# A change to a kernel

A Trainium2 kernel in Tile for eight cores. Each change is traced through the code before it is run; then its result is given, and at the end why.

## The inputs

From the reference program:

~~~python
kernel_name = 'mk_flamingo_gated_d1_seqx_r4_3c7e83'
~~~

The reference program's inputs, by name, type and shape, before any split over the cores:

~~~text
x: bfloat16 [16, 512, 256]
ctx_1024: bfloat16 [16, 1601, 256]
g_xattn: bfloat16 [1]
g_ffn: bfloat16 [1]
L0_xattn_Wq: bfloat16 [256, 256]
L0_xattn_bq: bfloat16 [256]
L0_xattn_Wk: bfloat16 [256, 256]
L0_xattn_bk: bfloat16 [256]
L0_xattn_Wv: bfloat16 [256, 256]
L0_xattn_bv: bfloat16 [256]
L0_xattn_Wo: bfloat16 [256, 256]
L0_xattn_bo: bfloat16 [256]
L0_ffn_gw1: bfloat16 [64, 256]
L0_ffn_gb1: bfloat16 [64]
L0_ffn_gw2: bfloat16 [8, 64]
L0_ffn_gb2: bfloat16 [8]
L0_ffn_qWm: bfloat16 [256, 256]
L0_ffn_qU: bfloat16 [8, 256, 16]
L0_ffn_qS: bfloat16 [8, 16]
L0_ffn_qV: bfloat16 [8, 16, 256]
L0_ffn_qb: bfloat16 [256]
L0_ffn_kWm: bfloat16 [256, 256]
L0_ffn_kU: bfloat16 [8, 256, 16]
L0_ffn_kS: bfloat16 [8, 16]
L0_ffn_kV: bfloat16 [8, 16, 256]
L0_ffn_kb: bfloat16 [256]
L0_ffn_vWm: bfloat16 [256, 256]
L0_ffn_vU: bfloat16 [8, 256, 16]
L0_ffn_vS: bfloat16 [8, 16]
L0_ffn_vV: bfloat16 [8, 16, 256]
L0_ffn_vb: bfloat16 [256]
L0_ffn_oWm: bfloat16 [256, 256]
L0_ffn_oU: bfloat16 [8, 256, 16]
L0_ffn_oS: bfloat16 [8, 16]
L0_ffn_oV: bfloat16 [8, 16, 256]
L0_ffn_ob: bfloat16 [256]
~~~

## The kernel

This version passes the check below.

~~~python
import numpy as np
import concourse.tile as tile
import concourse.bass as bass
from concourse import mybir
F32 = mybir.dt.float32
BF = mybir.dt.bfloat16
ALU = mybir.AluOpType
ACTF = mybir.ActivationFunctionType
ET = mybir.EngineType
RC_MAX = 2.0 ** 60
RC_MIN = 2.0 ** -100
C, T, S, H, D = 256, 512, 1601, 16, 16
E, R = 8, 16
def input_shard_spec():
    ax = ("core_a", "core_b", "hbm")
    return {"x": (ax, None, None), "ctx_1024": (ax, None, None)}
class Clock:
    def __init__(self):
        self.pe = self.dve = self.ready = 0.0
        self.fresh = True
        self.cols = 0
class Dve:
    def __init__(self, eng, clk):
        self._e, self._c = eng, clk
    def __getattr__(self, name):
        f = getattr(self._e, name)
        def call(*a, **k):
            out = a[0] if a else k["out"]
            src = a[1] if len(a) > 1 else k.get("in_", k.get("in0"))
            n = 1
            for d in (src if name in ("max", "bn_stats", "bn_aggr") else out).shape[1:]:
                n *= d
            rate = 0.55 if getattr(src, "dtype", None) == BF and out.dtype == BF else 1.04
            c = self._c
            if c.fresh:
                c.dve = max(c.dve, c.pe + 0.15)
                c.fresh = False
            c.dve += 0.1 + rate * n / 1000
            return f(*a, **k)
        return call
class Pe:
    def __init__(self, eng, clk):
        self._e, self._c = eng, clk
    def _add(self, out):
        n = 1
        for d in out.shape[1:]:
            n *= d
        self._c.pe += max(n, 64) / 1950 + 0.01
        self._c.cols += n
        self._c.fresh = True
    def matmul(self, out, lhsT, rhs, **k):
        if lhsT.shape[0] > 64 and lhsT.shape[1] > 32:
            self._add(out)
        return self._e.matmul(out, lhsT=lhsT, rhs=rhs, **k)
    def transpose(self, out, in_, ident):
        self._add(out)
        return self._e.transpose(out, in_, ident)
class Fill:
    def __init__(self):
        self.q = []
        self.urgent = []
        self.done = set()
        self.steps = 0
    def add(self, gen):
        self.q.append(gen)
    def step(self):
        while self.q:
            try:
                tok = next(self.q[0])
                if tok is not None:
                    self.done.add(tok)
                self.steps += 1
                return True
            except StopIteration:
                self.q.pop(0)
        return False
    def ustep(self):
        while self.urgent:
            try:
                tok = next(self.urgent[0])
                if tok is not None:
                    self.done.add(tok)
                return True
            except StopIteration:
                self.urgent.pop(0)
        return False
    def ensure(self, tok):
        while tok not in self.done:
            if not self.ustep() and not self.step():
                raise RuntimeError(f"no work left that makes {tok}")
    def drain(self):
        while self.step():
            pass
def kernel(tc, ins, outs):
    nc = tc.nc
    out = outs[0]
    clk = Clock()
    V = Dve(nc.vector, clk)
    P = Pe(nc.tensor, clk)
    pools = []
    def pool(name, bufs, space=None):
        cm = tc.tile_pool(name=name, bufs=bufs, space=space) if space else tc.tile_pool(name=name, bufs=bufs)
        p = cm.__enter__()
        pools.append(cm)
        return p
    const = pool("const", 1)
    big = pool("big", 1)
    work = pool("work", 2)
    small = pool("small", 2)
    pp = pool("pp", 4)
    ps_s = pool("ps_s", 2, bass.MemoryType.PSUM)
    ps_av = pool("ps_av", 1, bass.MemoryType.PSUM)
    ps_m = pool("ps_m", 1, bass.MemoryType.PSUM)
    def ld(eng, shape, src, name, dt=BF):
        t = const.tile(shape, dt, name=name)
        eng.dma_start(out=t[:], in_=src)
        return t
    x_sb = [big.tile([128, 4, C], BF, name=f"x{b}") for b in range(2)]
    ctx_sb = [big.tile([128, 13, C], BF, name=f"ctx{b}") for b in range(2)]
    def load_x(b, eng):
        eng.dma_start(out=x_sb[b][:], in_=ins["x"][b, :, :].rearrange("(m p) c -> p m c", p=128))
    def load_ctx(b, c0, c1, eng):
        if c1 <= 12:
            eng.dma_start(out=ctx_sb[b][:, c0:c1, :],
                          in_=ins["ctx_1024"][b, c0 * 128:c1 * 128, :].rearrange("(k p) c -> p k c", p=128))
        else:
            eng.dma_start(out=ctx_sb[b][0:65, 12, :], in_=ins["ctx_1024"][b, 1536:1601, :])
    def wload(name, eng):
        return ld(eng, [128, 2, C], ins[name][:, :].rearrange("(t p) c -> p t c", p=128), name)
    def colload(name, eng):
        return ld(eng, [128, 2], ins[name][:].rearrange("(t p) -> p t", p=128), name)
    def bcast(name, n, eng):
        return ld(eng, [128, n], ins[name][:][None, :].to_broadcast([128, n]), name)
    ident = const.tile([128, 128], BF, name="ident")
    nc.gpsimd.memset(ident[:], 0.0)
    nc.gpsimd.affine_select(out=ident[:], in_=ident[:], compare_op=ALU.not_equal, fill=1.0, base=0,
                            pattern=[[-1, 128]], channel_multiplier=1)
    epst = const.tile([128, 1], F32, name="epst")
    nc.gpsimd.memset(epst[:], 1e-5)
    tab = np.zeros((128, 2 + 8 + 8 + 4 + 8), np.float32)
    pidx = np.arange(128)
    tab[:, 0] = (pidx % 32) < 16
    tab[:, 1] = (pidx % 32) >= 16
    tab[pidx, 2 + pidx // 16] = 1.0
    tab[:, 10:18] = np.arange(8)[None, :]
    tab[pidx, 18 + pidx // 32] = 1.0
    for i in range(8):
        tab[i % 4, 22 + i] = 1.0
    tabd = nc.inline_tensor(tab, name="ctab")
    load_x(0, nc.sync)
    Wq = wload("L0_xattn_Wq", nc.scalar)
    load_ctx(0, 0, 4, nc.sync)
    Wk = wload("L0_xattn_Wk", nc.scalar)
    ctab = ld(nc.sync, [128, 30], tabd[:, :], "ctab_sb", F32)
    bq = colload("L0_xattn_bq", nc.sync)
    Wv = wload("L0_xattn_Wv", nc.scalar)
    bvb = bcast("L0_xattn_bv", C, nc.sync)
    parm = ctab[:, 0:2]
    emask = ctab[:, 2:10]
    iota8 = ctab[:, 10:18]
    rowg = ctab[:, 18:22]
    headrow = ctab[0:32, 22:30]
    load_ctx(0, 4, 8, nc.sync)
    load_ctx(0, 8, 12, nc.sync)
    load_ctx(0, 12, 13, nc.sync)
    ones1 = const.tile([128, 1], F32, name="ones1")
    identf = const.tile([128, 128], F32, name="identf")
    etile = const.tile([128, 1], F32, name="etile")
    mhalf = const.tile([128, 4], F32, name="mhalf")
    kTs, vas = [], []
    for b in range(2):
        kTs.append(big.tile([128, 2, 1664], BF, name=f"kT{b}"))
        vas.append(big.tile([128, 13, 8, 4, 16], BF, name=f"va{b}"))
    fkTs = [big.tile([128, 2, T], BF, name=f"fkT{b}") for b in range(2)]
    fvas = [big.tile([128, 4, 8, 4, 16], BF, name=f"fva{b}") for b in range(2)]
    nc.gpsimd.memset(vas[0][:, 0:4, :, 1:3, :], 1.0)
    nc.gpsimd.memset(vas[0][:, 4:13, :, 1:3, :], 1.0)
    kdiag = [big.tile([128, 2, 32], BF, name=f"kdiag{b}") for b in range(2)]
    vdiag = [big.tile([32, 2, 8, 2, 16], BF, name=f"vdiag{b}") for b in range(2)]
    vl = big.tile([32, 8, 4, 16], BF, name="vl")
    for b in range(2):
        nc.gpsimd.memset(kdiag[b][:], 0.0)
    nc.gpsimd.memset(vl[:, :, 1:3, :], 1.0)
    load_x(1, nc.sync)
    for c0 in (0, 4, 8, 12):
        load_ctx(1, c0, min(c0 + 4, 12) if c0 < 12 else 13, nc.sync)
    Wo = wload("L0_xattn_Wo", nc.sync)
    gx = bcast("g_xattn", 1, nc.sync)
    gf = bcast("g_ffn", 1, nc.sync)
    nc.gpsimd.memset(vas[1][:, :, :, 1:3, :], 1.0)
    nc.gpsimd.memset(ones1[:], 1.0)
    nc.gpsimd.tensor_copy(identf[:], ident[:])
    nc.gpsimd.memset(etile[:], 2.718281828459045)
    nc.gpsimd.memset(mhalf[:], -0.5)
    for b in range(2):
        nc.gpsimd.memset(fvas[b][:, :, :, 1:3, :], 1.0)
    fw = {}
    fb = {}
    for p in "qkvo":
        fw[p + "Wm"] = wload(f"L0_ffn_{p}Wm", nc.sync)
        fw[p + "V"] = ld(nc.sync, [128, C], ins[f"L0_ffn_{p}V"][:, :, :].rearrange("e r d -> (e r) d"), p + "V")
        u = const.tile([128, 2, E, R], BF, name=p + "U")
        for t in range(2):
            nc.sync.dma_start(out=u[:, t, :, :], in_=ins[f"L0_ffn_{p}U"][:, t * 128:(t + 1) * 128, :].rearrange("e p r -> p e r"))
        fw[p + "U"] = u
        fw[p + "S"] = ld(nc.sync, [128, 1], ins[f"L0_ffn_{p}S"][:, :].rearrange("e r -> (e r)")[:, None], p + "S")
    fb["q"] = colload("L0_ffn_qb", nc.sync)
    fb["v"] = bcast("L0_ffn_vb", C, nc.sync)
    gw1 = ld(nc.sync, [64, C], ins["L0_ffn_gw1"][:, :], "gw1")
    gw2 = ld(nc.sync, [8, 64], ins["L0_ffn_gw2"][:, :], "gw2")
    gb1 = ld(nc.sync, [64, 1], ins["L0_ffn_gb1"][:][:, None], "gb1")
    gb2b = bcast("L0_ffn_gb2", 8, nc.sync)
    banks = [ps_av.tile([128, T], F32, name="bank0"), ps_m.tile([128, T], F32, name="bank1")]
    cur = [0]
    def psm(shape, dt, name):
        b = banks[1 - cur[0]][:]
        if dt == BF:
            b = b.bitcast(BF)
        n = int(np.prod(shape[1:]))
        v = b[0:shape[0], 0:n]
        if len(shape) == 3:
            v = v.rearrange("p (a c) -> p a c", a=shape[1])
        elif len(shape) == 4:
            v = v.rearrange("p (a b c) -> p a b c", a=shape[1], b=shape[2])
        return v
    man = tc.manual_schedule(engines={ET.PE, ET.Activation, ET.DVE})
    man.__enter__()
    nc.scalar.preload_act_table_set("natural_log_exp_and_others")
    def evac(dst, src, act):
        if act:
            nc.scalar.activation(dst, src, ACTF.Copy)
        else:
            V.tensor_copy(dst, src)
    def wtrans(W, pt):
        for it in range(2):
            for ot in range(2):
                P.transpose(pt[:, it, ot * 128:(ot + 1) * 128], W[:, ot, it * 128:(it + 1) * 128], ident[:])
    def masked_wo(pt, bias_name, pl, name):
        w = pl.tile([128, 2, 2, C], BF, name=name)
        for t in range(2):
            for par in range(2):
                V.tensor_scalar(w[:, t, par, :], pt(t), parm[:, par:par + 1], None, op0=ALU.mult)
        nc.sync.dma_start(out=w[0:1, 0, 1, :], in_=ins[bias_name][:][None, :])
        return w
    def ln_stats(src, st, mv, ms):
        for m in ms:
            V.bn_stats(st[:, m, :], src[:, m, :])
        for m in ms:
            V.bn_aggr(mv[:, m, :], st[:, m, :])
    def ln_rstd(mv, rstd):
        nc.scalar.activation(rstd[:], mv[:, :, 1], ACTF.Ln, bias=epst[:], scale=1.0)
        nc.scalar.activation(rstd[:], rstd[:], ACTF.Exp, scale=-0.5)
    def ln_rstd_pool(mv, rstd):
        V.tensor_scalar(rstd[:], mv[:, :, 1], 1e-5, None, op0=ALU.add)
        clk.dve += 1.3
        nc.gpsimd.tensor_tensor(rstd[:], rstd[:], mhalf[:], op=ALU.pow)
    def ln_apply(xn, src, mv, rstd, m):
        V.tensor_scalar(xn[:, m, :], src[:, m, :], mv[:, m, 0:1], rstd[:, m:m + 1], op0=ALU.subtract, op1=ALU.mult)
    def xn_trans(xn, pt, ms):
        for m in ms:
            for ct in range(2):
                P.transpose(pt[:, ct, m * 128:(m + 1) * 128], xn[:, m, ct * 128:(ct + 1) * 128], ident[:])
    def proj_mm(p, WT, t, rhs, c0, n):
        for ct in range(2):
            P.matmul(p, lhsT=WT[:, ct, t * 128:(t + 1) * 128], rhs=rhs[:, ct, c0:c0 + n], start=ct == 0, stop=ct == 1)
    def q_evac(qm, p, bias, t, par):
        V.tensor_scalar(qm[:, t, par, :], p, bias[:, t:t + 1], parm[:, par:par + 1], op0=ALU.add, op1=ALU.mult)
    def v_mm(p, srcT, WT, kt, n):
        for ct in range(2):
            P.matmul(p, lhsT=srcT[:, ct, kt * 128:kt * 128 + n], rhs=WT[:, ct, :], start=ct == 0, stop=ct == 1)
    def v_evac(va, kt, p, bias, n):
        V.tensor_tensor(va[:n, kt, :, 0:4:3, :], p.rearrange("p (i a d) -> p i a d", a=2, d=16),
                                bias[:n].rearrange("p (i a d) -> p i a d", a=2, d=16), op=ALU.add)
    def new_ln(tagp):
        st = small.tile([128, 4, 6], F32, name=f"st{tagp}", tag="st")
        mv = small.tile([128, 4, 2], F32, name=f"mv{tagp}", tag="mv")
        rstd = small.tile([128, 4], F32, name=f"rstd{tagp}", tag="rstd")
        xn = work.tile([128, 4, C], BF, name=f"xn{tagp}", tag="xn", bufs=1)
        xnT = work.tile([128, 2, T], BF, name=f"xnT{tagp}", tag="xnT")
        return st, mv, rstd, xn, xnT
    def new_qm(tagp):
        return work.tile([128, 2, 2, T], BF, name=f"qm{tagp}", tag="qm")
    WT = {k: const.tile([128, 2, C], BF, name=f"{k}T") for k in ("Wq", "Wk", "Wv")}
    wz = const.tile([128, T], BF, name="wz")
    bqf = const.tile([128, 2], F32, name="bqf")
    qms = {}
    ctxT = [work.tile([128, 2, 1664], BF, name=f"ctxT{b}", tag="ctxT", bufs=1) for b in range(1)]
    def kw(kt):
        return 65 if kt == 12 else 128
    def ctx_trans(b, c0, pt):
        for kt in range(c0, min(c0 + 4, 13)):
            n = kw(kt)
            for ct in range(2):
                P.transpose(pt[:, ct, (kt - c0) * 128:(kt - c0) * 128 + n], ctx_sb[b][:n, kt, ct * 128:(ct + 1) * 128], ident[:n, :n])
    def ctx_trans_evac(b, c0, pt, dst, act=False):
        w = sum(kw(kt) for kt in range(c0, min(c0 + 4, 13)))
        evac(dst[:, :, c0 * 128:c0 * 128 + w], pt[:, :, :w], act)
        return w
    sA = ps_s.tile([128, 3, T], F32, name="sA", tag="s")
    sB = ps_s.tile([128, 3, T], F32, name="sB", tag="s")
    sAb = [sA[:, i, :].bitcast(BF) for i in range(3)]
    sBb = [sB[:, i, :].bitcast(BF) for i in range(3)]
    w3 = [a[:, 0:512].rearrange("p (t c) -> p t c", t=2) for a in sAb]
    qm0 = new_qm("c0")
    qms[("c", 0)] = qm0
    st0, mv0, rstd0, xn0, xnT0 = new_ln("c0")
    ctxT0 = ctxT[0]
    pxT = sBb[0].rearrange("p (t c) -> p t c", t=2)
    pcT = psm([128, 2, T], BF, "pcT")
    def warm(n):
        for _ in range(n):
            nc.tensor.matmul(sB[:, 2, :], lhsT=wz[:, 0:128], rhs=wz[:], start=True, stop=True)
    nc.vector.memset(wz[:], 1.0)
    warm(7)
    ln_stats(x_sb[0], st0, mv0, range(4))
    ln_rstd(mv0, rstd0)
    wtrans(Wq, w3[0])
    evac(WT["Wq"][:], w3[0], True)
    warm(2)
    ctx_trans(0, 0, pcT)
    evac(ctxT0[:, :, 0:512], pcT[:], True)
    wtrans(Wk, w3[1])
    evac(WT["Wk"][:], w3[1], True)
    warm(4)
    for m in range(4):
        ln_apply(xn0, x_sb[0], mv0, rstd0, m)
    xn_trans(xn0, pxT, range(4))
    V.tensor_copy(bqf[:], bq[:])
    evac(xnT0[:], pxT[:], False)
    pk = banks[0][:]
    proj_mm(pk[:], WT["Wk"], 0, ctxT0, 0, 512)
    evac(kTs[0][:, 0, 0:512], pk[:], True)
    pcT1 = psm([128, 2, T], BF, "pcT1")
    ctx_trans(0, 4, pcT1)
    evac(ctxT0[:, :, 512:1024], pcT1[:], True)
    proj_mm(sB[:, 1, :], WT["Wq"], 0, xnT0, 0, T)
    q_evac(qm0, sB[:, 1, :], bqf, 0, 0)
    wtrans(Wv, w3[2])
    evac(WT["Wv"][:], w3[2], False)
    pk1 = psm([128, T], F32, "pk1")
    proj_mm(pk1[:], WT["Wk"], 0, ctxT0, 512, 512)
    evac(kTs[0][:, 0, 512:1024], pk1[:], True)
    F = Fill()
    def k_step(WTk, srcT, kT, t, c0, w):
        p = psm([128, T], F32, "kp")
        hs = [(h, min(256, w - h)) for h in range(0, w, 256)]
        for h, n in hs:
            proj_mm(p[:, h:h + n], WTk, t, srcT, c0 + h, n)
        for h, n in hs:
            V.tensor_copy(kT[:, t, c0 + h:c0 + h + n], p[:, h:h + n])
    def v_step(WTv, srcT, va, bias, kts, nw):
        p = psm([128, 2, C], F32, "vp")
        for i, kt in enumerate(kts):
            v_mm(p[:nw(kt), i, :], srcT, WTv, kt, nw(kt))
        for i, kt in enumerate(kts):
            v_evac(va, kt, p[:nw(kt), i, :], bias, nw(kt))
    def t_part(b, cT, c0):
        pt = psm([128, 2, T], BF, "ctp")
        ctx_trans(b, c0, pt)
        w = sum(kw(kt) for kt in range(c0, min(c0 + 4, 13)))
        for h in range(0, w, 256):
            n = min(256, w - h)
            V.tensor_copy(cT[:, :, c0 * 128 + h:c0 * 128 + h + n], pt[:, :, h:h + n])
    def k_part(b, cT, c0, t):
        k_step(WT["Wk"], cT, kTs[b], t, c0 * 128, sum(kw(kt) for kt in range(c0, min(c0 + 4, 13))))
        F.done.add(("k", b, t, c0 // 4))
        if c0 == 12:
            V.tensor_tensor(kdiag[b][:, t, 0:4], kTs[b][:, t, 1600:1601].to_broadcast([128, 4]), rowg, op=ALU.mult)
    def v_part(b, cT, k0):
        if k0 == 12:
            p = psm([128, 2, C], F32, "vp12")
            for o, src, n in ((p[0:64, 0, :], cT, 64), (p[64:128, 0, :], cT, 64), (p[0:32, 1, :], cT, 1)):
                for ct in range(2):
                    lh = src[:, ct, 1536:1600] if n == 64 else src[:, ct, 1600:1601].to_broadcast([128, 32])
                    P.matmul(o, lhsT=lh, rhs=WT["Wv"][:, ct, :], start=ct == 0, stop=ct == 1)
            v_evac(vas[b], 12, p[:, 0, :], bvb, 128)
            V.tensor_tensor(vl[:, :, 0:4:3, :], p[0:32, 1, :].rearrange("p (i a d) -> p i a d", a=2, d=16),
                            bvb[0:32].rearrange("p (i a d) -> p i a d", a=2, d=16), op=ALU.add)
            for par in range(2):
                V.tensor_tensor(vdiag[b][:, par, :, :, :].rearrange("p i a d -> p i (a d)"),
                                vl[:, :, 2 * par:2 * par + 2, :].rearrange("p i a d -> p i (a d)"),
                                headrow[:, :, None].to_broadcast([32, 8, 32]), op=ALU.mult)
            F.done.add(("v", b, 12))
            return
        kts = range(k0, min(k0 + 2, 13))
        v_step(WT["Wv"], cT, vas[b], bvb, kts, kw)
        for kt in kts:
            F.done.add(("v", b, kt))
    def chunk_gen(b, cT, c0):
        t_part(b, cT, c0)
        yield
        for t in range(2):
            k_part(b, cT, c0, t)
            yield
        for k0 in range(c0, min(c0 + 4, 13), 2):
            v_part(b, cT, k0)
            yield
    def prep_c0():
        F.done.add(("k", 0, 0, 1))
        plan = ["v0", "v2", "t8", "v4", "k8", "v6", "t12", "v8", "k12", "q", "v10", "v12"]
        for p in plan:
            n = int(p[1:] or 0)
            if p[0] == "v":
                v_part(0, ctxT0, n)
            elif p[0] == "t":
                t_part(0, ctxT0, n)
            elif p[0] == "k":
                k_part(0, ctxT0, n, 0)
            else:
                q_evac_step(0, 1)
                F.done.add(("q", "c", 0, 0, 1))
            yield
        for c0 in (0, 4, 8, 12):
            k_part(0, ctxT0, c0, 1)
            yield
        q_step(qm0, xnT0, WT["Wq"], bqf, 1)
        for par in range(2):
            F.done.add(("q", "c", 0, 1, par))
        yield
    def q_evac_step(t, par):
        p = psm([128, T], F32, "qp")
        proj_mm(p[:], WT["Wq"], t, xnT0, 0, T)
        q_evac(qm0, p[:], bqf, t, par)
    def q_step(qm, xnT, WTq, bias, t):
        p = psm([128, T], F32, "qp")
        q = work.tile([128, T], BF, name="qraw", tag="qraw")
        for h in (0, 256):
            proj_mm(p[:, h:h + 256], WTq, t, xnT, h, 256)
        for h in (0, 256):
            V.tensor_scalar(q[:, h:h + 256], p[:, h:h + 256], bias[:, t:t + 1], None, op0=ALU.add)
        for par in range(2):
            V.tensor_scalar(qm[:, t, par, :], q[:], parm[:, par:par + 1], None, op0=ALU.mult)
    def ln_gen(src, L):
        st, mv, rstd, xn, xnT = L
        for m in range(4):
            ln_stats(src, st, mv, [m])
            yield
        ln_rstd_pool(mv, rstd)
        yield
        for m in range(0, 4, 2):
            ln_apply(xn, src, mv, rstd, m)
            ln_apply(xn, src, mv, rstd, m + 1)
            yield
        pt = psm([128, 2, T], BF, "xnTp")
        xn_trans(xn, pt, range(4))
        evac(xnT[:], pt[:], False)
        yield
    def prep_c1():
        L = new_ln("c1")
        yield from ln_gen(x_sb[1], L)
        qm = new_qm("c1")
        qms[("c", 1)] = qm
        for t in range(2):
            q_step(qm, L[4], WT["Wq"], bqf, t)
            F.done.add(("q", "c", 1, t, 0))
            F.done.add(("q", "c", 1, t, 1))
            yield
        cT = work.tile([128, 2, 1664], BF, name="ctxT1", tag="ctxT", bufs=1)
        for c0 in (0, 4, 8, 12):
            t_part(1, cT, c0)
            yield
            k_part(1, cT, c0, 0)
            yield
        for k0 in range(0, 13, 2):
            v_part(1, cT, k0)
            yield
        F.add(prep_weights())
        F.add(prep_c1b(cT))
    def prep_c1b(cT):
        for c0 in (0, 4, 8, 12):
            k_part(1, cT, c0, 1)
            yield
    UT = const.tile([128, 4, C], BF, name="UT")
    WmT = const.tile([128, 2, 2, 2, 128], BF, name="WmT")
    WmTv = const.tile([128, 2, C], BF, name="WmTv")
    WoT = []
    WmTo = []
    consts = {}
    def prep_weights():
        tg = const.tile([128, 2], F32, name="tg")
        e2 = const.tile([128, 2], F32, name="e2")
        V.tensor_scalar(e2[:, 0:1], gx[:], 40.0, None, op0=ALU.min)
        V.tensor_scalar(e2[:, 1:2], gf[:], 40.0, None, op0=ALU.min)
        yield
        nc.scalar.activation(e2[:], e2[:], ACTF.Exp, scale=2.0)
        yield
        yield
        yield
        V.tensor_scalar(e2[:], e2[:], 1.0, None, op0=ALU.add)
        V.reciprocal(e2[:], e2[:])
        V.tensor_scalar(tg[:], e2[:], -2.0, 1.0, op0=ALU.mult, op1=ALU.add)
        consts["tgx"] = tg[:, 0:1]
        consts["tgf"] = tg[:, 1:2]
        pt = psm([128, 2, C], BF, "pt_Wo")
        wtrans(Wo, pt)
        WoT.append(masked_wo(lambda t: pt[:, t, :], "L0_xattn_bo", const, "WoT"))
        yield
        for i, p in enumerate("qkv"):
            pt = psm([128, 2, C], BF, f"pt_{p}")
            wtrans(fw[p + "Wm"], pt)
            if p == "v":
                V.tensor_copy(WmTv[:], pt[:])
            else:
                for t in range(2):
                    V.tensor_copy(WmT[:, t, i, :, :], pt[:, :, t * 128:(t + 1) * 128])
            yield
        pt = psm([128, 2, C], BF, "pt_o")
        wtrans(fw["oWm"], pt)
        WmTo.append(masked_wo(lambda t: pt[:, t, :], "L0_ffn_ob", const, "WmTo"))
        yield
        gw1T = const.tile([128, 2, 64], F32, name="gw1T")
        pt = psm([128, 2, 64], BF, "gw1p")
        for ct in range(2):
            P.transpose(pt[:, ct, :], gw1[:, ct * 128:(ct + 1) * 128], ident[:64, :64])
        V.tensor_copy(gw1T[:], pt[:])
        consts["gw1T"] = gw1T
        yield
        gw2T = const.tile([64, 8], F32, name="gw2T")
        pt = psm([64, 8], BF, "gw2p")
        P.transpose(pt[:], gw2[:], ident[:8, :8])
        V.tensor_copy(gw2T[:], pt[:])
        consts["gw2T"] = gw2T
        qbf = const.tile([128, 2], F32, name="qbf")
        V.tensor_copy(qbf[:], fb["q"][:])
        gb1f = const.tile([64, 1], F32, name="gb1f")
        V.tensor_copy(gb1f[:], gb1[:])
        consts["qbf"] = qbf
        consts["gb1f"] = gb1f
        yield
        for i, p in enumerate("qkvo"):
            pt = psm([128, C], BF, "utp")
            for t in range(2):
                P.transpose(pt[:, t * 128:(t + 1) * 128], fw[p + "U"][:, t].rearrange("p e r -> p (e r)"), ident[:])
            V.tensor_scalar(UT[:, i, :], pt[:], fw[p + "S"][:], None, op0=ALU.mult)
            yield
    x2 = [big.tile([128, 4, C], F32, name=f"x2_{b}") for b in range(2)]
    y = [big.tile([128, 4, C], BF, name=f"y{b}") for b in range(2)]
    fWoT = {}
    ons = {}
    ffn_state = {}
    pre_done = set()
    def pre_gen(b, m0):
        pre_done.add((b, m0))
        yield
        yield
        yield from ffn_pre(b, m0)
    def ffn_pre(b, m0):
        if m0 == 0:
            ffn_state[b] = new_ln(f"f{b}") + (small.tile([128, 2, 2], F32, name="pooled", tag="pooled"),)
        st, mv, rstd, xn, xnT, pooled = ffn_state[b]
        src = x2[b]
        on = ons[("c", b)]
        for m in range(m0, m0 + 2):
            if m > m0:
                yield
            p = psm([128, C], F32, "op")
            k = 0
            for t in range(2):
                for par in range(2):
                    P.matmul(p[:], lhsT=on[:, t, par, m * 128:(m + 1) * 128], rhs=WoT[0][:, t, par, :], start=k == 0, stop=k == 3)
                    k += 1
            V.scalar_tensor_tensor(src[:, m, :], p[:], consts["tgx"], x_sb[b][:, m, :], op0=ALU.mult, op1=ALU.add)
            ln_stats(src, st, mv, [m])
        V.tensor_scalar(rstd[:, m0:m0 + 2], mv[:, m0:m0 + 2, 1], 1e-5, None, op0=ALU.add)
        nc.gpsimd.tensor_tensor(rstd[:, m0:m0 + 2], rstd[:, m0:m0 + 2], mhalf[:, 0:2], op=ALU.pow)
        clk.dve += 1.0
        for m in range(m0, m0 + 2):
            ln_apply(xn, src, mv, rstd, m)
        yield
        pt = psm([128, 2, 256], BF, "xnTp")
        for m in range(m0, m0 + 2):
            for ct in range(2):
                P.transpose(pt[:, ct, (m - m0) * 128:(m - m0 + 1) * 128], xn[:, m, ct * 128:(ct + 1) * 128], ident[:])
        for ct in range(2):
            V.tensor_scalar(xnT[:, ct, m0 * 128:m0 * 128 + 256], pt[:, ct, :], 1.0, 0.0, op0=ALU.mult, op1=ALU.add,
                            accum_out=pooled[:, m0 // 2, ct:ct + 1])
        yield
    def ffn_gen(b):
        yield
        yield
        for m0 in (0, 2):
            if (b, m0) not in pre_done:
                yield from ffn_pre(b, m0)
        pre_done.difference_update({(b, 0), (b, 2)})
        st, mv, rstd, xn, xnT, pooled = ffn_state[b]
        hp = psm([64, 1], F32, "hp")
        for k in range(4):
            P.matmul(hp[:], lhsT=consts["gw1T"][:, k % 2, :], rhs=pooled[:, k // 2, k % 2:k % 2 + 1], start=k == 0, stop=k == 3)
        hr = small.tile([64, 1], F32, name="hr", tag="hr")
        V.tensor_scalar(hr[:], hp[:], 1.0 / T, consts["gb1f"][:], op0=ALU.mult, op1=ALU.add)
        hb = small.tile([64, 128], F32, name="hb", tag="hb", bufs=1)
        V.tensor_scalar(hb[:], hr[:].to_broadcast([64, 128]), 0.0, None, op0=ALU.max)
        yield
        lp = psm([128, 8], F32, "lp")
        P.matmul(lp[:], lhsT=hb[:], rhs=consts["gw2T"][:], start=True, stop=True)
        lg = small.tile([128, 8], F32, name="lg", tag="lg")
        V.tensor_tensor(lg[:], lp[:], gb2b[:], op=ALU.add)
        v8 = small.tile([128, 8], F32, name="v8", tag="v8")
        V.max(v8[:], lg[:])
        dv = small.tile([128, 1], F32, name="dv", tag="dv")
        V.tensor_tensor(dv[:], v8[:, 1:2], v8[:, 0:1], op=ALU.subtract)
        ex = small.tile([128, 1], F32, name="ex", tag="ex")
        nc.gpsimd.tensor_tensor(ex[:], etile[:], dv[:], op=ALU.pow)
        i8 = small.tile([128, 8], mybir.dt.uint32, name="i8", tag="i8")
        V.max_index(i8[:], v8[:], lg[:])
        i8f = small.tile([128, 2], F32, name="i8f", tag="i8f")
        V.tensor_copy(i8f[:], i8[:, 0:2])
        m0 = small.tile([128, 8], F32, name="m0", tag="m0")
        aa = small.tile([128, 2], F32, name="aa", tag="aa")
        for k in range(2):
            V.scalar_tensor_tensor(m0[:], iota8, i8f[:, k:k + 1], emask, op0=ALU.is_equal, op1=ALU.mult, accum_out=aa[:, k:k + 1])
        gr = small.tile([128, 1], F32, name="gr", tag="gr")
        V.tensor_scalar(gr[:], ex[:], 1.0, None, op0=ALU.add)
        V.reciprocal(gr[:], gr[:])
        gs = small.tile([128, 1], F32, name="gs", tag="gs")
        V.scalar_tensor_tensor(gs[:], aa[:, 1:2], ex[:], aa[:, 0:1], op0=ALU.mult, op1=ALU.add)
        gate = small.tile([128, 1], F32, name="gate", tag="gate")
        V.tensor_tensor(gate[:], gs[:], gr[:], op=ALU.mult)
        ug = work.tile([128, 4, C], BF, name="ug", tag="ug", bufs=1)
        V.tensor_scalar(ug[:], UT[:], gate[:], None, op0=ALU.mult)
        yield
        W = {}
        qm = new_qm(f"f{b}")
        qms[("s", b)] = qm
        def weff(i, p):
            wp = psm([128, 2, C], F32, "weff")
            for it in range(2):
                P.matmul(wp[:, it, :], lhsT=fw[p + "V"][:, it * 128:(it + 1) * 128], rhs=ug[:, i, :], start=True, stop=True)
            if p == "o":
                w = work.tile([128, 2, 2, C], BF, name=f"fWoT{b}", tag="fWoT")
                for par in range(2):
                    V.scalar_tensor_tensor(w[:, :, par, :], wp[:], parm[:, par:par + 1], WmTo[0][:, :, par, :], op0=ALU.mult, op1=ALU.add)
                fWoT[b] = w
                return
            W[p] = work.tile([128, 2, C], BF, name=f"fW{p}T{b}", tag=f"fW{p}T", bufs=1)
            V.tensor_tensor(W[p][:], wp[:], WmTv[:], op=ALU.add)
        def weff_qk(t):
            wp = psm([128, 2, 2, 128], F32, "weffqk")
            for i, p in enumerate("qk"):
                for it in range(2):
                    P.matmul(wp[:, i, it, :], lhsT=fw[p + "V"][:, it * 128:(it + 1) * 128], rhs=ug[:, i, t * 128:(t + 1) * 128], start=True, stop=True)
            w = work.tile([128, 2, 2, 128], BF, name=f"fWqk{b}{t}", tag=f"fWqk{t}", bufs=1)
            V.tensor_tensor(w[:], wp[:], WmT[:, t, :, :, :], op=ALU.add)
            return w
        def proj(p, w):
            for ct in range(2):
                P.matmul(p, lhsT=w[:, ct, :], rhs=xnT[:, ct, :], start=ct == 0, stop=ct == 1)
        def qk(t, w):
            p = psm([128, T], F32, "qp")
            proj(p[:], w[:, 0])
            q = work.tile([128, T], BF, name="qraw", tag="qraw")
            V.tensor_scalar(q[:], p[:], consts["qbf"][:, t:t + 1], None, op0=ALU.add)
            yield
            p = psm([128, T], F32, "kp")
            proj(p[:], w[:, 1])
            V.tensor_copy(fkTs[b][:, t, :], p[:])
            F.done.add(("fk", b, t))
            for par in range(2):
                V.tensor_scalar(qm[:, t, par, :], q[:], parm[:, par:par + 1], None, op0=ALU.mult)
                F.done.add(("q", "s", b, t, par))
            yield
        w0 = weff_qk(0)
        yield
        yield from qk(0, w0)
        weff(2, "v")
        yield
        for k0 in (0, 2):
            v_step(W["v"], xnT, fvas[b], fb["v"], [k0, k0 + 1], lambda kt: 128)
            for kt in (k0, k0 + 1):
                F.done.add(("fv", b, kt))
            yield
        w1 = weff_qk(1)
        yield
        yield from qk(1, w1)
        weff(3, "o")
        yield ("fwo", b)
    class Unit:
        __slots__ = ("typ", "kind", "b", "t", "par", "kt", "j", "q0", "w", "blk", "first", "last")
    def mk(typ, blk, kt, j):
        u = Unit()
        u.typ, u.blk, u.kt, u.j = typ, blk, kt, j
        u.kind, u.b, u.t, u.par, u.q0, u.w = (blk[k] for k in ("kind", "b", "t", "par", "q0", "w"))
        u.first = typ == "n" and kt == 0
        u.last = typ == "x" or (u.kind == "s" and kt == 3 and j == 3)
        return u
    def blocks(kind, b, qchunks):
        return [dict(kind=kind, b=b, t=t, par=par, q0=q0, w=w, av=None) for q0, w in qchunks for t in range(2) for par in range(2)]
    def plain(blk, nkt):
        nb = T // blk["w"]
        return [mk("n", blk, kp + i, j) for kp in range(0, nkt, max(nb, 1)) for j in range(4) for i in range(nb or 1)]
    def groups_c(b, qchunks):
        gs = []
        for blk in blocks("c", b, qchunks):
            us = plain(blk, 12)
            per = 3 * (T // blk["w"])
            gs += [(T // blk["w"], us[i:i + per]) for i in range(0, len(us), per)]
            gs.append((1, [mk("p", blk, 12, 0), mk("p", blk, 12, 2), mk("x", blk, 12, 0)]))
        return gs
    def groups_s(b, qchunks):
        gs = []
        for ws in sorted({w for _, w in qchunks}, reverse=True):
            us = [u for blk in blocks("s", b, [c for c in qchunks if c[1] == ws]) for u in plain(blk, 4)]
            per = 3 * (T // ws)
            gs += [(T // ws, us[i:i + per]) for i in range(0, len(us), per)]
        return gs
    CC = [[(0, T)], [(0, 256), (256, 256)]]
    CH = [[(0, T)], [(0, 256), (256, 128), (384, 128)]]
    groups = groups_c(0, CC[0]) + groups_c(1, CC[1]) + groups_s(0, CH[0]) + groups_s(1, CH[1])
    def need_S(u):
        if u.kind == "c":
            if not (u.b == 0 and u.t == 0 and u.kt < 8):
                F.ensure(("k", u.b, u.t, u.kt // 4))
            if not (u.b == 0 and u.t == 0 and u.par == 0):
                F.ensure(("q", "c", u.b, u.t, u.par))
        else:
            F.ensure(("q", "s", u.b, u.t, u.par))
            F.ensure(("fk", u.b, u.t))
    live = {}
    exp_end = {}
    exp_len = {}
    bucket = [0.0]
    def fill_step(slack, paced=False):
        if not F.q or clk.ready > clk.pe + slack or (paced and bucket[0] <= 0):
            return False
        clk.fresh = True
        c0 = clk.cols
        r = F.step()
        bucket[0] -= (clk.cols - c0) / 1950
        clk.ready = max(clk.ready, clk.dve + 0.2)
        return r
    def emit_S(g, idle=()):
        nb, us = groups[g]
        w = us[0].w
        s = ps_s.tile([128, 3, T], F32, name="s", tag="s")
        def view(a):
            return a[:, :, :w] if nb == 1 else a[:].rearrange("p b (h w) -> p (b h) w", w=w)
        sv = view(s)
        if g >= 2:
            clk.pe = max(clk.pe, exp_end[g - 2] + 0.1)
        clk.pe += 0.4
        for n in idle:
            P.matmul(s[:, 0, :n], lhsT=ident[:], rhs=xnT0[:, 0, :n], start=True, stop=True)
        for u in us:
            need_S(u)
        for i, u in sorted(enumerate(us), key=lambda iu: (iu[0] % nb, iu[0])):
            kT = kTs[u.b] if u.kind == "c" else fkTs[u.b]
            qm = qms[(u.kind, u.b)]
            if u.typ == "x":
                nc.tensor.matmul(sv[0:32, i, :], lhsT=kdiag[u.b][:, u.t, :], rhs=qm[:, u.t, u.par, u.q0:u.q0 + w], start=True, stop=True)
                continue
            for h in range(2 if u.typ == "p" else 1):
                r = slice(32 * (u.j + h), 32 * (u.j + h) + 32)
                if u.typ == "p":
                    o, ks = sv[64 * h:64 * h + 64, i, :], slice(1536, 1600)
                else:
                    o, ks = sv[:, i, :], slice(u.kt * 128, u.kt * 128 + 128)
                nc.tensor.matmul(o, lhsT=kT[r, u.t, ks], rhs=qm[r, u.t, u.par, u.q0:u.q0 + w], start=True, stop=True)
        pt = pp.tile([128, 3, T], BF, name="p", tag="p")
        pv = view(pt)
        if us[-1].typ == "x":
            nc.scalar.activation(pv[:, 0:2, :], sv[:, 0:2, :], ACTF.Exp, scale=0.25)
            nc.scalar.activation(pv[0:32, 2, :], sv[0:32, 2, :], ACTF.Exp, scale=0.25)
        else:
            nc.scalar.activation(pv[:, :len(us), :], sv[:, :len(us), :], ACTF.Exp, scale=0.25)
        live[g] = pv
        exp_len[g] = 0.051 + len(us) * w * 0.000834
        exp_end[g] = max(exp_end[g - 1] if g else 0.0, clk.pe + 0.2) + 0.051 + len(us) * w * 0.000834
    rc_all = big.tile([128, 256], F32, name="rc_all")
    rc_n = [0]
    vio = big.tile([128, 4], F32, name="vio")
    def range_check(dst, c0, c1):
        nc.vector.tensor_reduce(vio[:, 0:1], rc_all[:, c0:c1], axis=mybir.AxisListType.X, op=ALU.max)
        nc.vector.tensor_reduce(vio[:, 1:2], rc_all[:, c0:c1], axis=mybir.AxisListType.X, op=ALU.min)
        nc.vector.tensor_scalar(vio[:, 0:1], vio[:, 0:1], RC_MAX, None, op0=ALU.is_gt)
        nc.vector.scalar_tensor_tensor(dst, vio[:, 1:2], RC_MIN, vio[:, 0:1], op0=ALU.is_lt, op1=ALU.max)
    def fin_steps(blk, x, w, dst, pars):
        n = len(pars)
        nb = w // 32
        t1 = work.tile([128, T], F32, name="t1", tag="t1", bufs=1)
        V.transpose(t1[:, :n * w], x)
        yield
        rc = rc_all[:, rc_n[0]:rc_n[0] + n * nb]
        rc_n[0] += n * nb
        for i, par in enumerate(pars):
            V.reciprocal(rc[:, i * nb:(i + 1) * nb],
                                 t1[:, i * w:(i + 1) * w].rearrange("p (n r) -> p n r", r=32)[:, :, 16 if par == 0 else 0])
        ro = work.tile([128, T], F32, name="ro", tag="ro", bufs=1)
        V.transpose(ro[:, :n * w].rearrange("p (n r) -> p n r", r=32), rc[:, :, None].to_broadcast([128, n * nb, 32]))
        yield
        V.tensor_tensor(dst, x.rearrange("p (n w) -> p n w", n=n), ro[:, :n * w].rearrange("p (n w) -> p n w", n=n), op=ALU.mult)
        for par in pars:
            F.done.add(("on", blk["kind"], blk["b"], blk["q0"], blk["t"], par))
        yield
    def is_last(blk):
        return blk["kind"] == "s" and blk["b"] == 1 and blk["q0"] == CH[1][-1][0]
    last_av = {}
    def av_tile(blk):
        if not is_last(blk):
            cur[0] ^= 1
            return banks[cur[0]][:, :blk["w"]]
        t = blk["t"]
        if t not in last_av:
            if t == 1:
                F.drain()
            cur[0] ^= 1
            last_av[t] = banks[cur[0]]
        return last_av[t][:, blk["par"] * blk["w"]:(blk["par"] + 1) * blk["w"]]
    def emit_AV(g):
        clk.pe = max(clk.pe, exp_end[g] + 0.2)
        ended = False
        nb, us = groups[g]
        w = us[0].w
        pv = live.pop(g)
        for i, u in enumerate(us):
            blk = u.blk
            F.ensure(("v" if u.kind == "c" else "fv", u.b, u.kt))
            if blk["av"] is None:
                blk["av"] = av_tile(blk)
                if (u.kind, u.b) not in ons:
                    ons[(u.kind, u.b)] = work.tile([128, 2, 2, T], BF, name=f"on{u.kind}{u.b}", tag="on")
            clk.pe += 0.4 / len(us)
            va = vas[u.b] if u.kind == "c" else fvas[u.b]
            if u.typ == "x":
                nc.tensor.matmul(blk["av"], lhsT=vdiag[u.b][:, u.par, 4 * u.t:4 * u.t + 4, :, :].rearrange("p i a d -> p (i a d)"),
                                 rhs=pv[0:32, i, :], start=False, stop=True, skip_group_check=True)
            for h in range({"n": 1, "p": 2, "x": 0}[u.typ]):
                rows = slice(64 * h, 64 * h + 64) if u.typ == "p" else slice(0, 128)
                j = u.j + h
                nc.tensor.matmul(blk["av"][32 * j:32 * j + 32, :],
                                 lhsT=va[rows, u.kt, 4 * u.t + j, 2 * u.par:2 * u.par + 2, :].rearrange("p a d -> p (a d)"),
                                 rhs=pv[rows, i, :], start=u.first, stop=u.typ == "p" or (u.kind == "s" and u.kt == 3))
            if u.last:
                while F.ustep():
                    pass
                on = ons[(u.kind, u.b)]
                clk.fresh = True
                blk["free"] = 0.0
                if is_last(blk):
                    if u.par == 1:
                        F.urgent.append(fin_steps(blk, last_av[u.t][:, :2 * w], w, on[:, u.t, :, u.q0:u.q0 + w], (0, 1)))
                else:
                    xo = work.tile([128, T], F32, name="xo", tag="xo")
                    V.tensor_copy(xo[:, :w], blk["av"])
                    blk["free"] = clk.dve + 0.2
                    F.urgent.append(fin_steps(blk, xo[:, :w], w, on[:, u.t, u.par:u.par + 1, u.q0:u.q0 + w], (u.par,)))
                if (u.t, u.par) == (1, 1) and (u.kind == "c" or is_last(blk)):
                    while F.ustep():
                        pass
                    hook()
                clk.fresh = True
                ended = True
        return ended
    ylast = big.tile([128, C + 2], BF, name="ylast")
    def self_out(b, ms, key, last=False):
        F.ensure(("fwo", b))
        on = ons[("s", b)]
        n = len(ms)
        if last:
            p = ps_s.tile([128, 3, T], F32, name="op3", tag="s")[:, 0, 0:C].rearrange("p (n c) -> p n c", n=1)
        else:
            p = psm([128, n, C], F32, "op2")
        for i, m in enumerate(ms):
            k = 0
            for t in range(2):
                for par in range(2):
                    F.ensure(("on", "s", b, key, t, par))
                    P.matmul(p[:, i, :], lhsT=on[:, t, par, m * 128:(m + 1) * 128], rhs=fWoT[b][:, t, par, :], start=k == 0, stop=k == 3)
                    k += 1
        if last:
            range_check(vio[:, 3:4], n_checked[0], rc_n[0])
            V.tensor_tensor(ylast[:, C:C + 2], vio[:, 2:4], vio[:, 2:4], op=ALU.max)
        a = ms[0]
        V.scalar_tensor_tensor(ylast[:, None, 0:C] if last else y[b][:, a:a + n, :], p, consts["tgf"], x2[b][:, a:a + n, :],
                               op0=ALU.mult, op1=ALU.add)
    ov = out[:, :, :].rearrange("(r l) (m p) c -> l m p r c", l=2, p=128)
    def gather(ev, src):
        with tc.collective(replica_groups=[list(range(8))], shared_outs=[ev[:]], sems=1) as cc:
            (recv,) = cc.sems
            cc.remote_dma_broadcast_einops(ev[:].rearrange("p r m c -> p r (m c)"), src.rearrange("p m c -> p (m c)"),
                                           remote_sem=recv, repeat="R p f -> S p R f")
            cc.wait_inc(recv, 16, acquire=[ev[:]])
    def send(b, m0, m1):
        n = m1 - m0
        last = b == 1 and m1 == 4 and n < 4
        ev = big.tile([128, 8, n, C + 2 if last else C], BF, name=f"every{b}_{m0}", tag=f"every{n if not last else 0}")
        gather(ev, ylast[:, None, :] if last else y[b][:, m0:m1, :])
        for m in range(n):
            nc.sync.dma_start(out=ov[b, m0 + m], in_=ev[:, :, m, 0:C])
        return ev
    def slow_attn(kind, b):
        kT, va = (kTs[b], vas[b]) if kind == "c" else (fkTs[b], fvas[b])
        nk = S if kind == "c" else T
        nkt = (nk + 127) // 128
        qm = qms[(kind, b)]
        on = work.tile([128, 2, 2, T], BF, name=f"son{kind}{b}", tag="on")
        ons[(kind, b)] = on
        for t in range(2):
            for par in range(2):
                cur[0] = 0
                av = banks[0]
                for j in range(4):
                    r = slice(32 * j, 32 * j + 32)
                    mrow = psm([128, T], F32, "mrow")
                    for qt in range(4):
                        mc = small.tile([128, 4], F32, name="mc", tag="mc")
                        ch = list(range(0, nk, T))
                        for ci, k0 in enumerate(ch):
                            n = min(T, nk - k0)
                            sp = ps_s.tile([128, 3, T], F32, name="smax", tag="s")
                            nc.tensor.matmul(sp[:, 0, :n], lhsT=qm[r, t, par, qt * 128:(qt + 1) * 128], rhs=kT[r, t, k0:k0 + n], start=True, stop=True)
                            nc.vector.tensor_reduce(mc[:, ci:ci + 1], sp[:, 0, :n], axis=mybir.AxisListType.X, op=ALU.max)
                        mb = small.tile([128, 128], F32, name="mb", tag="mb", bufs=1)
                        m1 = small.tile([128, 1], F32, name="m1", tag="m1")
                        nc.vector.tensor_reduce(m1[:], mc[:, :len(ch)], axis=mybir.AxisListType.X, op=ALU.max)
                        nc.vector.tensor_copy(mb[:], m1[:].to_broadcast([128, 128]))
                        nc.tensor.transpose(mrow[:, qt * 128:(qt + 1) * 128], mb[:], identf[:])
                    ms = work.tile([128, T], F32, name="ms", tag="t1", bufs=1)
                    nc.vector.tensor_copy(ms[:], mrow[:])
                    for kt in range(nkt):
                        n = min(128, nk - kt * 128)
                        sp = ps_s.tile([128, 3, T], F32, name="sslow", tag="s")
                        nc.tensor.matmul(sp[:n, 0, :], lhsT=kT[r, t, kt * 128:kt * 128 + n], rhs=qm[r, t, par, :], start=True, stop=True)
                        d = work.tile([128, T], F32, name="sd", tag="xo")
                        nc.vector.tensor_tensor(d[:n, :], sp[:n, 0, :], ms[:n, :], op=ALU.subtract)
                        p = pp.tile([128, 3, T], BF, name="sp", tag="p")
                        nc.scalar.activation(p[:n, 0, :], d[:n, :], ACTF.Exp, scale=0.25)
                        nc.tensor.matmul(av[r, :], lhsT=va[:n, kt, 4 * t + j, 2 * par:2 * par + 2, :].rearrange("p a d -> p (a d)"),
                                         rhs=p[:n, 0, :], start=kt == 0, stop=kt == nkt - 1)
                xo = work.tile([128, T], F32, name="xo", tag="xo")
                nc.vector.tensor_copy(xo[:], av[:])
                rc_n[0] = 0
                for _ in fin_steps(dict(kind=kind, b=b, t=t, q0=0), xo[:], T, on[:, t, par:par + 1, :], (par,)):
                    pass
    def slow_path():
        for b in range(2):
            L = new_ln(f"slow{b}")
            for _ in ln_gen(x_sb[b], L):
                pass
            qms[("c", b)] = new_qm(f"slow{b}")
            for t in range(2):
                q_step(qms[("c", b)], L[4], WT["Wq"], bqf, t)
            slow_attn("c", b)
            for _ in ffn_gen(b):
                pass
            slow_attn("s", b)
            for m in (0, 2):
                self_out(b, [m, m + 1], 0)
            send(b, 0, 4)
    evs = []
    def out_gen(b, q0, w, key):
        last = b == 1 and q0 == CH[1][-1][0]
        if not last:
            yield
        ms = list(range(q0 // 128, (q0 + w) // 128))
        for i in range(0, len(ms), 2):
            self_out(b, ms[i:i + 2], key, last)
            if not last:
                yield
        evs.append(send(b, q0 // 128, (q0 + w) // 128))
        yield
    def phase():
        if ("f", 1) in F.done:
            return "f1" if ("fwo", 1) not in F.done else "o"
        return "f0" if ("f", 0) in F.done and ("fwo", 0) not in F.done else "c"
    def slack():
        return {"f1": 0.35, "f0": 0.25}.get(phase(), 9.0)
    def hook():
        for b in range(2):
            if ("on", "c", b, 0, 1, 1) in F.done and len(CC[b]) > 1 and ("fp", b) not in F.done:
                F.done.add(("fp", b))
                F.add(pre_gen(b, 0))
            if ("on", "c", b, CC[b][-1][0], 1, 1) in F.done and ("f", b) not in F.done:
                F.done.add(("f", b))
                F.add(ffn_gen(b))
            for q0, w in CH[b]:
                if (("on", "s", b, q0, 1, 1) in F.done and ("o", b, q0) not in F.done
                        and (b == 1 or ("q", "s", 1, 1, 1) in F.done)):
                    F.done.add(("o", b, q0))
                    F.q.insert(0, out_gen(b, q0, w, q0))
    F.add(prep_c0())
    F.add(prep_c1())
    G = len(groups)
    n_checked = []
    emit_S(0)
    emit_S(1)
    idle = ()
    ends = [max(g for g in range(G) if (groups[g][1][0].kind, groups[g][1][0].b) == ("c", b)) for b in range(2)]
    quiet = [0]
    def idle_cols(g, ph):
        quiet[0] += 1
        return (512, 512) if quiet[0] % 2 == 0 else (512, 256)
    for g in range(G + 1):
        if g + 2 < G:
            emit_S(g + 2, idle)
        n0 = F.steps
        ended = emit_AV(g - 1) if g else False
        clk.fresh = True
        ph = phase()
        room = exp_len.get(g + 1, 0.0) - 0.9
        bucket[0] = min(bucket[0] + room, 0.6)
        if ended and ph != "o":
            pass
        elif ph == "f1":
            while F.steps - n0 < 2 and fill_step(0.35):
                pass
        F.ustep()
        hook()
        if ended and ph != "o":
            pass
        elif ph in ("f0", "c"):
            if F.steps == n0:
                fill_step(0.3, True)
        elif ph == "o" and F.steps == n0:
            fill_step(0.5)
        if ph == "o":
            F.ustep()
            hook()
        idle = ()
        if clk.cols >= 400:
            quiet[0] = 0
        elif exp_len.get(g + 2, 0.0) > 1.1:
            idle = idle_cols(g, ph)
        clk.cols = 0
        if ph == "o" and not n_checked:
            range_check(vio[:, 2:3], 0, rc_n[0])
            n_checked.append(rc_n[0])
    while F.ustep():
        pass
    hook()
    F.drain()
    ev = evs[-1]
    fl = small.tile([128, 1], F32, name="fl", tag="fl")
    nc.vector.tensor_reduce(fl[:], ev[:, :, 0, C], axis=mybir.AxisListType.X, op=ALU.max)
    fp = psm([1, 1], F32, "fp")
    nc.tensor.matmul(fp[:], lhsT=fl[:], rhs=ones1[:], start=True, stop=True)
    fi = small.tile([1, 1], mybir.dt.int32, name="fi", tag="fi")
    nc.vector.tensor_copy(fi[:], fp[:])
    man.__exit__(None, None, None)
    rv = nc.values_load(fi[0:1, 0:1], min_val=0, max_val=128)
    with tc.If(rv != 0, preferred_fallthrough_block=False):
        slow_path()
    for cm in reversed(pools):
        cm.__exit__(None, None, None)
~~~

## The check

Each version is built for the chip and then run in the instruction-level simulator with its race detector on. The run must end, and the outputs must be finite and agree with the reference within bounds. A version can fail by a data race, a semaphore race, a deadlock, NaN or inf, wrong values, a read of memory that it has not written, or a refusal by the build. The simulator fills memory that was never written with NaN and refuses most reads of bytes that still belong to an earlier tile. Tile gives a tile its slot at its first write; tiles of one tag take their slots in the order in which the code first writes them, while other ready work may be reordered; a deadlock over slots is found when the kernel is built.

## Change 1, to the kernel above

~~~diff
--- before.py
+++ after.py
@@ -788,6 +788,8 @@
         V.transpose(ro[:, :n * w].rearrange("p (n r) -> p n r", r=32), rc[:, :, None].to_broadcast([128, n * nb, 32]))
         yield
         V.tensor_tensor(dst, x.rearrange("p (n w) -> p n w", n=n), ro[:, :n * w].rearrange("p (n w) -> p n w", n=n), op=ALU.mult)
+        if is_last(blk):
+            flags(rc_n[0] - n * nb)
         for par in pars:
             F.done.add(("on", blk["kind"], blk["b"], blk["q0"], blk["t"], par))
         yield
@@ -850,7 +852,13 @@
                 clk.fresh = True
                 ended = True
         return ended
-    ylast = big.tile([128, C + 2], BF, name="ylast")
+    NF = 2 * 16
+    ylast = big.tile([128, C + NF + 2], BF, name="ylast")
+    def flags(c0):
+        rc = rc_all[:, c0:c0 + 8]
+        f = C + (c0 - n_checked[0]) * 2
+        nc.gpsimd.tensor_scalar(ylast[:, f:f + 8], rc, RC_MAX, None, op0=ALU.is_gt)
+        nc.gpsimd.tensor_scalar(ylast[:, f + 8:f + 16], rc, RC_MIN, None, op0=ALU.is_lt)
     def self_out(b, ms, key, last=False):
         F.ensure(("fwo", b))
         on = ons[("s", b)]
@@ -860,15 +868,14 @@
         else:
             p = psm([128, n, C], F32, "op2")
         for i, m in enumerate(ms):
+            if i:
+                yield
             k = 0
             for t in range(2):
                 for par in range(2):
                     F.ensure(("on", "s", b, key, t, par))
                     P.matmul(p[:, i, :], lhsT=on[:, t, par, m * 128:(m + 1) * 128], rhs=fWoT[b][:, t, par, :], start=k == 0, stop=k == 3)
                     k += 1
-        if last:
-            range_check(vio[:, 3:4], n_checked[0], rc_n[0])
-            V.tensor_tensor(ylast[:, C:C + 2], vio[:, 2:4], vio[:, 2:4], op=ALU.max)
         a = ms[0]
         V.scalar_tensor_tensor(ylast[:, None, 0:C] if last else y[b][:, a:a + n, :], p, consts["tgf"], x2[b][:, a:a + n, :],
                                op0=ALU.mult, op1=ALU.add)
@@ -882,7 +889,8 @@
     def send(b, m0, m1):
         n = m1 - m0
         last = b == 1 and m1 == 4 and n < 4
-        ev = big.tile([128, 8, n, C + 2 if last else C], BF, name=f"every{b}_{m0}", tag=f"every{n if not last else 0}")
+        ev = big.tile([128, 8, n, C + NF + 2 if last else C], BF, name=f"every{b}_{m0}", tag=f"every{n if not last else 0}",
+                      bufs=2 if n == 2 else 1)
         gather(ev, ylast[:, None, :] if last else y[b][:, m0:m1, :])
         for m in range(n):
             nc.sync.dma_start(out=ov[b, m0 + m], in_=ev[:, :, m, 0:C])
@@ -944,20 +952,18 @@
                 pass
             slow_attn("s", b)
             for m in (0, 2):
-                self_out(b, [m, m + 1], 0)
-            send(b, 0, 4)
+                for _ in self_out(b, [m, m + 1], 0):
+                    pass
+                send(b, m, m + 2)
     evs = []
     def out_gen(b, q0, w, key):
         last = b == 1 and q0 == CH[1][-1][0]
-        if not last:
-            yield
         ms = list(range(q0 // 128, (q0 + w) // 128))
         for i in range(0, len(ms), 2):
-            self_out(b, ms[i:i + 2], key, last)
+            yield from self_out(b, ms[i:i + 2], key, last)
+            evs.append(send(b, ms[i], ms[min(i + 1, len(ms) - 1)] + 1))
             if not last:
                 yield
-        evs.append(send(b, q0 // 128, (q0 + w) // 128))
-        yield
     def phase():
         if ("f", 1) in F.done:
             return "f1" if ("fwo", 1) not in F.done else "o"
@@ -977,10 +983,12 @@
                         and (b == 1 or ("q", "s", 1, 1, 1) in F.done)):
                     F.done.add(("o", b, q0))
                     F.q.insert(0, out_gen(b, q0, w, q0))
+                    clk.ready = max(clk.ready, clk.dve + 0.2)
     F.add(prep_c0())
     F.add(prep_c1())
     G = len(groups)
     n_checked = []
+    RC_LAST = sum(4 * w // 32 for ch in CC + CH for _, w in ch) - 4 * CH[1][-1][1] // 32
     emit_S(0)
     emit_S(1)
     idle = ()
@@ -1021,8 +1029,10 @@
         elif exp_len.get(g + 2, 0.0) > 1.1:
             idle = idle_cols(g, ph)
         clk.cols = 0
-        if ph == "o" and not n_checked:
-            range_check(vio[:, 2:3], 0, rc_n[0])
+        if rc_n[0] == RC_LAST and not n_checked and not F.urgent:
+            range_check(ylast[:, C + NF:C + NF + 1], 0, RC_LAST)
+            nc.vector.tensor_copy(ylast[:, C + NF + 1:C + NF + 2], ylast[:, C + NF:C + NF + 1])
+            clk.dve += 0.9
             n_checked.append(rc_n[0])
     while F.ustep():
         pass
@@ -1030,7 +1040,7 @@
     F.drain()
     ev = evs[-1]
     fl = small.tile([128, 1], F32, name="fl", tag="fl")
-    nc.vector.tensor_reduce(fl[:], ev[:, :, 0, C], axis=mybir.AxisListType.X, op=ALU.max)
+    nc.vector.tensor_reduce(fl[:], ev[:, :, 0, C:], axis=mybir.AxisListType.XY, op=ALU.max)
     fp = psm([1, 1], F32, "fp")
     nc.tensor.matmul(fp[:], lhsT=fl[:], rhs=ones1[:], start=True, stop=True)
     fi = small.tile([1, 1], mybir.dt.int32, name="fi", tag="fi")
~~~

### Trace

1. The hunks in order.
 - `fin_steps`: calls `flags(rc_n[0] - n * nb)` for the last chunk.
 - `ylast` grows to `C + NF + 2` = 290 columns; new `flags` makes two GpSimd `tensor_scalar` writes of 8 bf16 columns each.
 - `self_out` gains `if i: yield` inside its `for i, m` loop, with `p` (a PSUM bank view) taken before it; the range check leaves it.
 - `send`: wider last `ev`; `bufs=2` for tag `every2`.
 - `slow_path`: iterates `self_out`, sends in pairs.
 - `out_gen`: leading yield gone, one send per pair.
 - `hook`: raises `clk.ready`.
 - `RC_LAST`; the range check moves to `rc_n[0] == RC_LAST and not F.urgent` and writes `ylast`.
 - Final reduce over `ev[:, :, 0, C:]`, axis XY.

2. `RC_LAST`. CC gives 64 + (32+32) = 128, CH gives 64 + (32+16+16) = 128; total 256, less 4*128//32 = 16, so 240. `rc_all` has 256 columns. Each final `fin_steps` has n=2, nb=4, so 8 columns: 240..247, then 248..255.

3. Is `n_checked[0]` set before `flags`? The w=128 units of batch 1 are 8 blocks of 16 = 128 units, 12 per group. Block (256, t1, par1) ends at unit 63, in group 5. Its `fin_steps` brings `rc_n` to 240. Group 6 (72..83) holds unit 79, a `u.last`, and there `while F.ustep()` empties `urgent`. Nothing is appended, since that block is `is_last` with par 0. At the end of that iteration the check runs and `n_checked` becomes [240]. The next append is at unit 95, group 7. The question closes by that order.

4. `flags` indices. c0=240 gives f=C, writing C..C+15; c0=248 gives f=C+16, writing C+16..C+31. Columns C+32 and C+33 come from `range_check` and the copy. All 34 are written before the last `send`, which needs the ("on", ..., 1, 1) token added after `flags`. Operands are SBUF on both sides, so the Trainium skill's bar on GpSimd touching PSUM is not met. In `slow_path`, `q0=0` makes `is_last` false. Closed.

5. `send` and space. Before: every4 16384 bytes plus every2 8192 per partition; now every2 twice 8192. The total falls by 8 KiB, less about 0.7 KiB of wider flags. The third every2 tile waits for a slot, which Tile orders by the reads of the first. Closed.

6. `out_gen` for the last chunk has ms=[3], so `yield from` never yields; the generator ends on its first `next`, and `Fill.step` pops it and continues. `evs[-1]` is the last `send`. The XY reduce covers [8, 34]. Closed.

7. The yield in `self_out`. `p = psm([128, n, C], F32, "op2")` is `banks[1 - cur[0]]`, taken once. For n=2, m0 fills columns 0..255 of that bank, then the generator yields; m1 fills 256..511, and `V.scalar_tensor_tensor` reads both. Only `banks[0]` and `banks[1]` exist. Between two `F.step` calls the main loop can run `emit_AV`, whose `av_tile` does `cur[0] ^= 1; return banks[cur[0]]`. After one flip the new AV accumulator is exactly the bank that holds `p`. Question: can a flip fall between the two steps? The old `self_out` had no yield, so no such window existed.

8. Out generator for batch 1, q0=0 (ms=[0,1]). Its trigger is ("on","s",1,0,1,1). That block ends in the last w=256 group, and with phase "o" two `ustep` calls follow in that iteration. The third `fin_steps` stage, which adds the token, comes in the iteration of AV of w=128 group 0. `hook` then inserts `out_gen` and sets `clk.ready` to `clk.dve + 0.2`. The stage's multiply over 256 fp32 columns puts `clk.dve` at least 0.15 + 0.1 + 0.27 above `clk.pe`, so ready is at least pe + 0.72, above the 0.5 slack; `fill_step(0.5)` declines.

9. Next iteration, AV of group 1 (units 12..23): one exponential lasts about 0.051 + 12*128*0.000834 = 1.33, so `clk.pe` passes the limit. Unit 16 flips `cur`, then `fill_step` runs the first step: `p` is the bank not in use, m0 is computed into columns 0..255, and the generator yields. Phase "o" takes one fill step per iteration (`F.steps == n0`).

10. Next iteration, AV of group 2 (units 24..35): unit 31 ends a block and unit 32 begins another, so `av_tile` flips and the AV accumulator becomes the bank of `p`, columns 0..127. 56-continued wording not needed Those cells of m0's product now hold attention sums. The next fill step computes m1 and reads all of `p` into `y[1]`. If the pair were delayed, a flip also occurs in AV groups 4 and 5; group 3, and the later groups 6 and 7, have none.

11. Batch 0. With phase "o", the token falls in AV of w=256 group 0 and the fill is declined by the same `clk.ready`. m0 is computed after group 1, and group 2 (units 12..17) starts a block at unit 16, flipping onto `p`. Units 16 and 17 are j=0, kt=0 and 1, whose accumulation stays open until kt=3. m1's `start=True` then clears the bank's has_written bits over all four quadrants; by the Trainium skill's PSUM page the zero region is the whole 2 KiB bank times the written quadrants, so kt=2 overwrites the partial sum. If phase is still "f1" there, two steps in one iteration could avoid this pair, but step 10 stands apart from it.

12. Is it a race? The two uses are on one queue for TensorE, and Tile tracks the banks' accesses for the DVE read, so the accesses are ordered and merely land on live data. The values are finite: unnormalised exponential sums in place of projection products. A group check could object to the start in step 11, but the printed lines do not show that rule.

13. Weighing. The flags, the range count, the slots and the final reduce close. The one fault is `p` held across `if i: yield` while `av_tile` hands its bank to a new block. It rests on the pacing in steps 8 to 10, which follows from the printed clock, and any schedule with a block start in the window meets it. The forecast is finite wrong output rows for the paired `self_out` calls; a refusal by a group check is the lesser possibility.

Verdict before the run: it gives wrong values (chance of passing: 10 in 100).

### Result

The version was refused by the build.

~~~text
AssertionError: In a pool, same tags must have the same bufs, align_bytes and offset, but bufs 2 != 1 or align_bytes 32 != 32 or offset None != None for every0
~~~

## Trying a fix

The message says tag every0 in one pool was asked for with bufs 2 and with bufs 1. The fast last send has b=1, m0=3, m1=4, n=1: every0, bufs 1. The change's `send(b, m, m + 2)` in `slow_path` gives b=1, m0=2, m1=4, n=2. There `n < 4` still makes `last` true, so the tag is every0, bufs is 2, and one-row `ylast` would be sent for two rows. The old `send(b, 0, 4)` escaped by n=4. `last` must mean the single-row flag send, so `n == 1` cures both; equal bufs would leave the wrong source. Separately, steps 7 to 10 hold: `p` lives across `if i: yield` while `av_tile` flips onto its bank. Each row needs its own view, emptied before the yield.

~~~diff
--- before.py
+++ after.py
@@ -863,21 +863,19 @@
         F.ensure(("fwo", b))
         on = ons[("s", b)]
-        n = len(ms)
-        if last:
-            p = ps_s.tile([128, 3, T], F32, name="op3", tag="s")[:, 0, 0:C].rearrange("p (n c) -> p n c", n=1)
-        else:
-            p = psm([128, n, C], F32, "op2")
         for i, m in enumerate(ms):
             if i:
                 yield
+            if last:
+                p = ps_s.tile([128, 3, T], F32, name="op3", tag="s")[:, 0, 0:C].rearrange("p (n c) -> p n c", n=1)
+            else:
+                p = psm([128, 1, C], F32, "op2")
             k = 0
             for t in range(2):
                 for par in range(2):
                     F.ensure(("on", "s", b, key, t, par))
-                    P.matmul(p[:, i, :], lhsT=on[:, t, par, m * 128:(m + 1) * 128], rhs=fWoT[b][:, t, par, :], start=k == 0, stop=k == 3)
+                    P.matmul(p[:, 0, :], lhsT=on[:, t, par, m * 128:(m + 1) * 128], rhs=fWoT[b][:, t, par, :], start=k == 0, stop=k == 3)
                     k += 1
-        a = ms[0]
-        V.scalar_tensor_tensor(ylast[:, None, 0:C] if last else y[b][:, a:a + n, :], p, consts["tgf"], x2[b][:, a:a + n, :],
-                               op0=ALU.mult, op1=ALU.add)
+            V.scalar_tensor_tensor(ylast[:, None, 0:C] if last else y[b][:, m:m + 1, :], p, consts["tgf"], x2[b][:, m:m + 1, :],
+                                   op0=ALU.mult, op1=ALU.add)
     ov = out[:, :, :].rearrange("(r l) (m p) c -> l m p r c", l=2, p=128)
     def gather(ev, src):
@@ -889,5 +887,5 @@
     def send(b, m0, m1):
         n = m1 - m0
-        last = b == 1 and m1 == 4 and n < 4
+        last = b == 1 and m1 == 4 and n == 1
         ev = big.tile([128, 8, n, C + NF + 2 if last else C], BF, name=f"every{b}_{m0}", tag=f"every{n if not last else 0}",
                       bufs=2 if n == 2 else 1)
~~~

Only the fast last send now uses every0; all pair sends use every2 with bufs 2 and take `y[b]`. No PSUM view crosses a yield, so a bank flip finds no unread product. The extra multiply-add per pair moves the pacing, but the flag check depends on `ustep` order. The remaining risks are reuse of every2 slots by seven pair collectives, some inside the If arm, and the new GpSimd flag operations, neither of which the refused build is known to have cleared. Chance of passing: 77 in 100.

The patched version passed the check.

The pass confirms that `n == 1` removes the clash, also for the slow path's call; the patched version was not run on a chip. It cures the fault and keeps the split of `self_out`, giving up the single multiply-add per pair. The hunk for `p` was never run alone, so it is not proven. The forecast's "No PSUM view crosses a yield" is too wide: `fin_steps` still holds `last_av[u.t][:, :2 * w]` across yields.

## Why change 1 failed

One tag of a pool has one `bufs`. `send` picks the tag by `last` but `bufs` by `n`, so the two agree only while `last` implies a single row. The body of `tc.If(rv != 0, ...)` is built whatever `rv` will be at run time, so its calls count too. Before the change `send` passed no `bufs` at all, and no two of its calls could differ.

On a chip. The build refuses this version, so no program exists and nothing reaches a chip.

The trace in hindsight. Step 5 failed. It handled `bufs=2 if n == 2 else 1` as space only and took for granted that n = 2 always means `every2`. No step evaluated `last` for the new call `send(b, m, m + 2)`; step 1 listed that hunk as "sends in pairs" and nothing came back to it. The two callers make nine calls with six distinct argument sets; tabulated as b, m0, m1, n, `last`, tag and bufs, these show the clash.

Step 5's flag growth is also off: 8\*32\*2 + 32\*2 = 576 bytes, not about 0.7 KiB. Its 8 KiB fall holds for `every4` and `every2` alone: the call with b=1, m0=2, m1=4 also asks for a two-row `every0` tile of 8\*2\*290\*2 = 9280 bytes, which step 5 left out.

Steps 7 to 11 describe `p` held across a yield while `av_tile` flips banks. That danger stands in the printed code, but its effect was not run, and the patched version does not have it. Step 13 counted the slots as closed and `p` as the one fault, and ranked a run-time fault first without checking the new argument that the build examines earlier.

To carry over. When a change adds a per-tile `bufs` or alters a helper's arguments, tabulate tag and bufs for every call, including the calls in a rarely taken `tc.If` body. Re-evaluate there each special-case test, such as `n < 4`, that the old arguments kept false.
